# A change to a kernel

A Trainium2 kernel in raw Bass. Each change is traced through the code before it is run; then its result is given, and at the end why.

## The inputs

From the reference program:

~~~python
kernel_name = 'mk_conv_attn_hybrid_d2_conv_nhwc384_0b9d5f'
~~~

The reference program's inputs, by name, type and shape:

~~~text
x: float32 [8, 32, 32, 384]
L0_conv_qkv_w: float32 [384, 1152]
L0_conv_qkv_b: float32 [1152]
L0_conv_proj_w: float32 [384, 384]
L0_conv_proj_b: float32 [384]
L0_conv_rel_pos_h: float32 [63, 64]
L0_conv_rel_pos_w: float32 [63, 64]
L1_attn_Wq: float32 [384, 384]
L1_attn_Wk: float32 [384, 384]
L1_attn_Wv: float32 [384, 384]
L1_attn_Wo: float32 [384, 384]
L1_attn_bo: float32 [384]
L1_ffn_c_fc_1: float32 [1536, 32]
L1_ffn_c_fc_2: float32 [1, 12]
L1_ffn_c_proj_1: float32 [32, 1536]
L1_ffn_c_proj_2: float32 [12, 1]
~~~

## The kernel

This version passes the check below. Parts that the changes do not touch are left out, as marked.

~~~python
from contextlib import ExitStack
import concourse.bass as bass
from concourse import mybir
F32 = mybir.dt.float32
F16 = mybir.dt.float16
BF16 = mybir.dt.bfloat16
ALU = mybir.AluOpType
ACT = mybir.ActivationFunctionType
AX = mybir.AxisListType
P = 128
IMG = 32
T = IMG * IMG
NT = T // P
C = 384
NC_ = C // P
NH = 6
HD = 64
NPAIR = NH // 2
BANK = 512
NREL = 2 * IMG - 1
GC = 12
FF = 1536
NF = FF // P
FA, FB = 32, 12
SCALE = HD ** -0.5
MSCALE = 64.0
MASKED = -1.0e30
BETWEEN = {0: (0, 1), 1: (2,), 3: (3,)}
ROW_AFTER = 5
RING = 4
ROW_LEAD = 3
NORM_STEPS = (9, 23, 27)
LAG = 3
STORES = 32
VW = 2 * HD + 1
def slot(h):
    return (h % 2) * NPAIR + h // 2
def own(h):
    return slice(0, HD) if h % 2 == 0 else slice(HD, P)
def other(h):
    return slice(HD, P) if h % 2 == 0 else slice(0, HD)
def crows(h):
    return slice(0, HD + 1) if h % 2 == 0 else slice(0, P)
def mrow(h):
    return HD if h % 2 == 0 else 0
class Mem:
    def xin_hi(self, c, t0, t1):
        return self.xin[:, t0:t1, c * P:(c + 1) * P].bitcast(F16)[:, :, 0:P]
    def xin_lo(self, c, t0, t1):
        return self.xin[:, t0:t1, c * P:(c + 1) * P].bitcast(F16)[:, :, P:2 * P]
def allocate(nc, ctx, m):
    def sb(name, shape, dt):
        return ctx.enter_context(nc.sbuf_tensor(name, shape, dt))
# ... lines 54 to 82 left out
    m.qb = sb("qb", [P, NH, T], F16)
# ... lines 84 to 101 left out
    m.ps = ctx.enter_context(nc.psum_tensor("ps", [P, 8, BANK], F32))
class Prologue:
    NS = 5
    def __init__(self, nc, ctx, m, d, norm, qkv, stored):
# ... lines 106 to 122 left out
        self.loads = [ctx.enter_context(nc.semaphore(f"const_load{i}")) for i in range(self.NS)]
        names = ("ffn_in", "first_in", "rel_in", "biases_in", "hi_done", "lo_done", "ident_made", "group_made", "anti_made", "bv_made", "ka_made", "made",
                 "filled", "zeroed", "cp_mm", "cp_out", "c1_mm", "c1_hi", "c1_lo", "rel_mm", "rel_out", "rel_hi", "bias_hi", "bias_lo", "const_dve")
        self.s = {n: ctx.enter_context(nc.semaphore(f"const_{n}")) for n in names}
# ... lines 127 to 140 left out
    def weight_high(self, act, i):
        _, hi, _ = self.pieces[i]
        act.wait_ge(self.loads[i % self.NS], 16 * (i // self.NS + 1))
        self.nc.scalar.activation(hi, self.stage[i % self.NS], ACT.Copy).then_inc(self.s["hi_done"], 1)
    def weight_low(self, dve, i):
        _, hi, lo = self.pieces[i]
        dve.wait_ge(self.s["hi_done"], i + 1)
        self.nc.vector.tensor_tensor(lo, self.stage[i % self.NS], hi, ALU.subtract).then_inc(self.s["lo_done"], 1)
    def scalar(self, act):
        nc, m, d, s, norm, qkv = self.nc, self.m, self.d, self.s, self.norm, self.qkv
# ... lines 151 to 177 left out
    def vector(self, dve):
        nc, m, s, norm, qkv = self.nc, self.m, self.s, self.norm, self.qkv
        nc.vector.memset(m.kc[0:HD, NPAIR:NH, :], 0.0).then_inc(s["zeroed"], 1)
        nc.vector.memset(m.qc[0:HD, NPAIR:NH, :], 0.0)
        nc.vector.memset(m.kc[HD:HD + 1, 0:NPAIR, :], MSCALE)
        dve.wait_ge(s["zeroed"], 1)
        nc.vector.memset(m.kc[0:1, NPAIR:NH, :], MSCALE)
        for n in range(2 * NC_):
            dve.wait_ge(norm.s["copied"], norm.s.at("copied", n + 1))
            norm.stats(dve, n, n).then_inc(norm.s["stats"], 1)
            if n % 2 == 1:
# ... lines 189 to 234 left out
    def gpsimd(self, pool):
        nc, m, s, norm, qkv = self.nc, self.m, self.s, self.norm, self.qkv
        count = dict.fromkeys(("filled", "ident_made", "group_made", "anti_made", "bv_made", "ka_made", "made"), 0)
        def done(name):
            count[name] += 1
            pool.wait_ge(s[name], count[name])
        def fill(ap, value, made="filled"):
            nc.gpsimd.memset(ap, value).then_inc(s[made], 1)
            done(made)
        def carve(ap, op, fill_value, base, pattern, mult, made="filled"):
            nc.gpsimd.affine_select(out=ap, in_=ap, compare_op=op, fill=fill_value, base=base, pattern=pattern, channel_multiplier=mult).then_inc(s[made], 1)
            done(made)
# ... lines 247 to 279 left out
        for i in range(NPAIR):
            pool.wait_ge(qkv.s["lo"], qkv.s.at("lo", 2 * i + 2))
            for parity in range(2):
                qkv.turn(pool, 1, i, parity)
        pool.wait_ge(qkv.s["turned_lo"], qkv.s.at("turned_lo", NH))
        pool.wait_ge(s["biases_in"], 16 * 6)
    def tensor(self, pe):
# ... lines 287 to 316 left out
    def ready(self, pe):
        pe.wait_ge(self.s["lo_done"], len(self.pieces))
        pe.wait_ge(self.s["const_dve"], 1)
class Counters:
    def __init__(self, nc, ctx, prefix, **each):
        self.handles = {n: ctx.enter_context(nc.semaphore(f"{prefix}_{n}")) for n in each}
        self.each, self.image = each, 0
    def of(self, image):
        view = Counters.__new__(Counters)
        view.handles, view.each, view.image = self.handles, self.each, image
        return view
    def __getitem__(self, name):
        return self.handles[name]
    def at(self, name, n):
        return self.image * self.each[name] + n
def flat(ap):
    return ap.rearrange("p a b -> p (a b)")
def tiles(ap):
    return ap.rearrange("p (t q) -> p t q", q=P)
class Norm:
    COUNTS = dict(transposed=6, copied=6, stats=6, agg=3, mean_mm=1, mean_out=1, dev=2, dev2=1, var_mm=1, var_eps=1, rstd=1, shift=1,
                  normed=6, hi=6, lo=6)
    def __init__(self, nc, m, s):
        self.nc, self.m, self.s = nc, m, s
        self.mean_g, self.dev, self.tvar, self.veps, self.rstd, self.shift = (m.small[:, i, 0:NC_] for i in range(6))
    def held(self, n):
        return (self.m.hT, self.m.lT)[n % 2][:, NC_ - 1, :].bitcast(F32)
    def unit(self, n):
        c, hf = n // 2, n % 2
        return self.m.xin[:, 4 * hf:4 * hf + 4, c * P:(c + 1) * P]
    def transposes(self, pe, n, bank):
        c, hf = n // 2, n % 2
        for t in range(4 * hf, 4 * hf + 4):
            mm = self.nc.tensor.transpose(self.m.ps[:, bank, (t % 4) * P:(t % 4 + 1) * P], self.m.xin[:, t, c * P:(c + 1) * P], self.m.ident[:, :])
        return mm
    def copy(self, act, n, bank):
        self.nc.scalar.activation(self.unit(n), tiles(self.m.ps[:, bank, :]), ACT.Copy).then_inc(self.s["copied"], 1)
    def stats(self, dve, n, bank):
        return self.nc.vector.bn_stats(self.m.gstats[:, n % 2, :], self.m.ps[:, bank, :])
    def aggregate(self, dve, c):
        self.nc.vector.bn_aggr(self.m.gmv[:, c, :], self.m.gstats[:, :, :]).then_inc(self.s["agg"], 1)
        dve.wait_ge(self.s["agg"], self.s.at("agg", c + 1))
    def average(self, pe, bank, value):
        for i in range(NC_):
            near = [k for k in range(NC_) if abs(k - i) <= 1]
            for k in near:
                mm = self.nc.tensor.matmul(self.m.ps[:, bank, i:i + 1], self.m.group[:, k, i * P:(i + 1) * P], value(k),
                                           start=(k == near[0]), stop=(k == near[-1]))
        return mm
    def means(self, pe, bank):
        pe.wait_ge(self.s["agg"], self.s.at("agg", NC_))
        return self.average(pe, bank, lambda k: self.m.gmv[:, k, 0:1])
    def mean_out(self, dve, bank):
        return self.nc.vector.tensor_copy(self.mean_g, self.m.ps[:, bank, 0:NC_])
    def deviations(self, dve):
        nc, s, m = self.nc, self.s, self.m
        nc.vector.tensor_tensor(self.dev, m.gmv[:, :, 0], self.mean_g, ALU.subtract).then_inc(s["dev"], 1)
        dve.wait_ge(s["dev"], s.at("dev", 1))
        nc.vector.tensor_tensor(self.tvar, self.dev, self.dev, ALU.mult).then_inc(s["dev"], 1)
        dve.wait_ge(s["dev"], s.at("dev", 2))
        nc.vector.tensor_tensor(self.tvar, self.tvar, m.gmv[:, :, 1], ALU.add).then_inc(s["dev2"], 1)
    def variances(self, pe, bank):
        pe.wait_ge(self.s["dev2"], self.s.at("dev2", 1))
        return self.average(pe, bank, lambda k: self.tvar[:, k:k + 1])
    def eps(self, dve, bank):
        return self.nc.vector.tensor_scalar(self.veps, self.m.ps[:, bank, 0:NC_], 1e-5, None, ALU.add)
    def root(self, pool):
        self.nc.gpsimd.tensor_tensor(self.rstd, self.veps, self.m.minus_half[:, 0:NC_], ALU.pow).then_inc(self.s["rstd"], 1)
    def shifts(self, dve):
        dve.wait_ge(self.s["rstd"], self.s.at("rstd", 1))
        self.nc.vector.scalar_tensor_tensor(self.shift, self.mean_g, -1.0, self.rstd, ALU.mult, ALU.mult).then_inc(self.s["shift"], 1)
    def normalise(self, act, n):
        c, s = n // 2, self.s
        if n == 0:
            act.wait_ge(s["shift"], s.at("shift", 1))
        if n >= 2:
            act.wait_ge(s["lo"], s.at("lo", n - 1))
        self.nc.scalar.activation(tiles(self.held(n)), self.unit(n), ACT.Identity, scale=self.rstd[:, c:c + 1],
                                  bias=self.shift[:, c:c + 1]).then_inc(s["normed"], 1)
    def high(self, act, n):
        c, hf = n // 2, n % 2
        act.wait_ge(self.s["normed"], self.s.at("normed", n + 1))
        self.nc.scalar.activation(self.m.xin_hi(c, 4 * hf, 4 * hf + 4), tiles(self.held(n)), ACT.Copy).then_inc(self.s["hi"], 1)
    def low(self, pool, n):
        c, hf = n // 2, n % 2
        half = slice(4 * hf, 4 * hf + 4)
        pool.wait_ge(self.s["hi"], self.s.at("hi", n + 1))
        self.nc.gpsimd.tensor_tensor(self.m.xin_lo(c, 4 * hf, 4 * hf + 4), tiles(self.held(n)), self.m.xin_hi(c, 4 * hf, 4 * hf + 4),
                                     ALU.subtract).then_inc(self.s["lo"], 1)
class FirstNorm(Norm):
    COUNTS = dict(Norm.COUNTS, lo=3, lo_dve=3)
    def held(self, n):
        return (self.m.hT, self.m.lT)[n % 2][:, n // 2, :].bitcast(F32)
    def low_wait(self, eng, n):
        name = "lo" if n % 2 == 0 else "lo_dve"
        eng.wait_ge(self.s[name], self.s.at(name, n // 2 + 1))
    def normalise_dve(self, dve, n):
        c = n // 2
        self.nc.vector.tensor_scalar(tiles(self.held(n)), self.unit(n), self.rstd[:, c:c + 1], self.shift[:, c:c + 1],
                                     ALU.mult, ALU.add).then_inc(self.s["normed"], 1)
    def low(self, pool, n):
        self.subtract(pool, self.nc.gpsimd, n, "lo")
    def low_dve(self, dve, n):
        self.subtract(dve, self.nc.vector, n, "lo_dve")
    def subtract(self, eng, engine, n, name):
        c, hf = n // 2, n % 2
        half = slice(4 * hf, 4 * hf + 4)
        eng.wait_ge(self.s["hi"], self.s.at("hi", n + 1))
        engine.tensor_tensor(self.m.xin_lo(c, 4 * hf, 4 * hf + 4), tiles(self.held(n)), self.m.xin_hi(c, 4 * hf, 4 * hf + 4),
                             ALU.subtract).then_inc(self.s[name], 1)
    def ready(self, pe, c):
        for n in (2 * c, 2 * c + 1):
            self.low_wait(pe, n)
class Projections:
    COUNTS = (dict(mm=6, hi=12, lo=12, turned_hi=6, turned_lo=6, rel_mm=4, rel_hi=16, rel_lo=16, v_mm=8, v32=8, v_lo=8), dict(mm=6, hi=12, lo=12, v_mm=8, v32=8, v_lo=8))
    def __init__(self, nc, m, layer, s):
        self.nc, self.m, self.layer, self.s = nc, m, layer, s
        self.wh, self.wl = m.wqkv_hi[layer], m.wqkv_lo[layer]
        self.ka = m.ka0 if layer == 0 else m.qb
        self.copied = None
        self.order = (0, 1, 2, 3, 4, 5) if layer == 0 else (0, 3, 1, 4, 2, 5)
        self.bank = (4, 6, 2, 4, 2, 4) if layer == 0 else (0, 2, 4, 6, 0, 2)
        self.before = (0, 0, 0, 2, 6, 8) if layer == 0 else (0, 0, 0, 0, 2, 4)
    def high(self, k, t0, t1):
        return self.m.xin_hi(k, t0, t1) if self.layer == 0 else self.m.hT[:, k, t0 * P:t1 * P]
    def low(self, k, t0, t1):
        return self.m.xin_lo(k, t0, t1) if self.layer == 0 else self.m.lT[:, k, t0 * P:t1 * P]
    def out2(self, i):
        return flat(self.m.ps[:, self.bank[i]:self.bank[i] + 2, :])
    def pair_products(self, pe, i, input_ready=None, part=(0, 2 * 3 * NC_), channel_ready=None):
        nc, m, s = self.nc, self.m, self.s
        if self.before[i] and part[0] == 0:
            pe.wait_ge(s["lo"], s.at("lo", self.before[i]))
        steps = [(w, x, k) for k in range(NC_) for w, x in ((self.wh, self.high), (self.wh, self.low), (self.wl, self.high))]
        if input_ready is None:
            order = [(n, j) for n in range(len(steps)) for j in range(2)]
        else:
            order = [(n, j) for j in range(2) for n in range(len(steps))]
        for n, j in order[part[0]:part[1]]:
            w, x, k = steps[n]
            if input_ready is not None and n % 3 == 0:
                input_ready(pe, j, k)
            if channel_ready is not None and n % 3 == 0 and j == 0:
                channel_ready(pe, k)
            mm = nc.tensor.matmul(m.ps[:, self.bank[i] + j, :], w[:, k, self.order[i] * P:(self.order[i] + 1) * P], x(k, 4 * j, 4 * j + 4),
                                  start=(n == 0), stop=(n == len(steps) - 1))
        if part[1] == len(order):
            mm.then_inc(s["mm"], 1)
    def fill(self, pe, begin, end):
        each = 2 * 3 * NC_
        for i in range(begin // each, (end - 1) // each + 1):
            self.pair_products(pe, i, part=(max(begin - i * each, 0), min(end - i * each, each)))
    def pair_high(self, act, i, heads=(0, 1)):
        nc, m, s = self.nc, self.m, self.s
        act.wait_ge(s["mm"], s.at("mm", i + 1))
        f = self.order[i]
        for e in heads:
            h = 2 * (f % NPAIR) + e
            dst = m.qa if f < NPAIR else self.ka
            if self.layer == 0:
                nc.scalar.activation(dst[own(h), slot(h), :], self.out2(i)[own(h), :], ACT.Identity, bias=m.bqk[own(h), f:f + 1]).then_inc(s["hi"], 1)
            else:
                nc.scalar.activation(dst[own(h), slot(h), :], self.out2(i)[own(h), :], ACT.Copy).then_inc(s["hi"], 1)
    def pair_low(self, dve, i, heads=(0, 1)):
        nc, m, s, layer = self.nc, self.m, self.s, self.layer
        f = self.order[i]
        for e in heads:
            h = 2 * (f % NPAIR) + e
            is_q = f < NPAIR
            src = m.qa if is_q else self.ka
            if layer == 0:
                dst = m.qb[own(h), slot(h), :] if is_q else m.kc[own(h), slot(h), :]
            else:
                dst = m.qa[other(h), slot(h), :] if is_q else m.kc[own(h), slot(h), :]
            dve.wait_ge(s["hi"], s.at("hi", 2 * i + e + 1))
            if layer == 0:
                last = nc.vector.scalar_tensor_tensor(dst, self.out2(i)[own(h), :], m.bqk[own(h), f:f + 1], src[own(h), slot(h), :],
                                                      ALU.add, ALU.subtract)
            else:
                last = nc.vector.tensor_tensor(dst, self.out2(i)[own(h), :], src[own(h), slot(h), :], ALU.subtract)
            if is_q and self.copied is None:
                last = nc.vector.tensor_copy(m.qc[own(h), slot(h), :], src[own(h), slot(h), :])
            elif layer == 1:
                last = nc.vector.tensor_copy(self.ka[other(h), slot(h), :], src[own(h), slot(h), :])
            last.then_inc(s["lo"], 1)
    def copy_queries(self, sp, p):
        m, s = self.m, self.s
        sp.wait_ge(s["hi"], s.at("hi", 2 * p + 2))
        for h in (2 * p, 2 * p + 1):
            sp.dma_start(m.qc[own(h), slot(h), :], m.qa[own(h), slot(h), :]).then_inc(self.copied["queries"], 16)
    def turned(self, part, p, parity):
        src, dst = ((self.m.qa, self.m.hT), (self.m.qb, self.m.lT))[part]
        rows = own(parity)
        return (dst[rows, p, :].rearrange("p (w h) -> p w h", w=IMG),
                src[rows, parity * NPAIR + p, :].rearrange("p (h w) -> p w h", h=IMG))
    def turn(self, pool, part, p, parity):
        dst, src = self.turned(part, p, parity)
        self.nc.gpsimd.tensor_scalar(dst, src, 1.0, 0.0, ALU.mult, ALU.add).then_inc(self.s[("turned_hi", "turned_lo")[part]], 1)
    def turn_all(self, pool):
        s = self.s
        for p in range(NPAIR):
            pool.wait_ge(s["lo"], s.at("lo", 2 * p + 2))
            for part in range(2):
                for parity in range(2):
                    self.turn(pool, part, p, parity)
        pool.wait_ge(s["turned_lo"], s.at("turned_lo", NH))
    def rel_base(self, parity, axis):
        return (HD if parity == 0 else 0) + IMG * axis
    def rel_out(self, n):
        return self.m.ps[:, 2 * (1 - n % 2):2 * (1 - n % 2) + 2, :].rearrange("p k (i c) -> p (k i) c", c=P)[:, :, 0:NPAIR * IMG]
    def rel_products(self, pe, n):
        nc, m, s = self.nc, self.m, self.s
        if n >= 2:
            pe.wait_ge(s["rel_lo"], s.at("rel_lo", 4 * (n - 1)))
        if n == 0:
            pe.wait_ge(s["turned_hi"], s.at("turned_hi", NH))
            pe.wait_ge(s["turned_lo"], s.at("turned_lo", NH))
        for i in range(8):
            pos = 8 * n + i
            t0 = IMG - 1 - pos
            terms = ((m.rel_hi, m.qa, m.hT), (m.rel_hi, m.qb, m.lT), (m.rel_lo, m.qa, m.hT))
            for k, (r, q, turned) in enumerate(terms):
                for parity, axis in ((0, 0), (1, 0), (0, 1), (1, 1)):
                    rows = own(parity)
                    b = self.rel_base(parity, axis)
                    o = self.rel_out(n)[b:b + IMG, i, :].rearrange("p (s w) -> p s w", s=NPAIR)
                    x = q[rows, parity * NPAIR:(parity + 1) * NPAIR, :] if axis == 0 else turned[rows, :, :]
                    mm = nc.tensor.matmul(o, r[rows, axis, t0:t0 + IMG], x.rearrange("p s (a b) -> p s a b", a=IMG)[:, :, pos, :],
                                          start=(k == 0), stop=(k == 2), skip_group_check=True)
        mm.then_inc(s["rel_mm"], 1)
    def rel_views(self, r, buf):
        n, parity, axis = r // 4, r // 2 % 2, r % 2
        b = self.rel_base(parity, axis)
        src = self.rel_out(n)[b:b + IMG, :, :].rearrange("p i (s w) -> p i s w", s=NPAIR)
        full = buf[b:b + IMG, parity * NPAIR:(parity + 1) * NPAIR, :].rearrange("p s (h w) -> p s h w", h=IMG)
        if axis == 0:
            return src.rearrange("p i s w -> p s i w"), full[:, :, 8 * n:8 * n + 8, :]
        return src.rearrange("p i s h -> p s h i"), full[:, :, :, 8 * n:8 * n + 8]
    def rel_high(self, act, r):
        act.wait_ge(self.s["rel_mm"], self.s.at("rel_mm", r // 4 + 1))
        src, dst = self.rel_views(r, self.m.qa)
        self.nc.scalar.activation(dst, src, ACT.Copy).then_inc(self.s["rel_hi"], 1)
    def rel_low(self, dve, r):
        dve.wait_ge(self.s["rel_hi"], self.s.at("rel_hi", r + 1))
        src, hi = self.rel_views(r, self.m.qa)
        _, lo = self.rel_views(r, self.m.qb)
        self.nc.vector.tensor_tensor(lo, src, hi, ALU.subtract).then_inc(self.s["rel_lo"], 1)
    def v_products(self, pe, t, channels=range(NC_)):
        nc, m, s = self.nc, self.m, self.s
        if t == 0 and self.layer == 1:
            pe.wait_ge(s["lo"], s.at("lo", 8))
        if t >= 2:
            pe.wait_ge(s["v32"], s.at("v32", t - 1))
        steps = [(x, w, k) for k in range(NC_) for x, w in ((self.high, self.wh), (self.high, self.wl), (self.low, self.wh))]
        for n, (x, w, k) in enumerate(steps):
            if k not in channels:
                continue
            mm = nc.tensor.matmul(m.ps[:, 6 + t % 2, 0:C], flat_tile(x(k, t, t + 1)), w[:, k, 2 * C:3 * C],
                                  start=(n == 0), stop=(self.layer == 1 and n == len(steps) - 1))
        if channels[-1] < NC_ - 1:
            return
        if self.layer == 0:
            mm = nc.tensor.matmul(m.ps[:, 6 + t % 2, 0:C], m.ones16[:, :], m.bv16[:, :], start=False, stop=True)
        mm.then_inc(s["v_mm"], 1)
    def v_high(self, act, t):
        nc, m, s = self.nc, self.m, self.s
        act.wait_ge(s["v_mm"], s.at("v_mm", t + 1))
        nc.scalar.activation(m.v[:, t, :, 0:HD], m.ps[:, 6 + t % 2, 0:C].rearrange("p (h d) -> p h d", d=HD), ACT.Copy)
        nc.scalar.activation(m.o[:, t, :], m.ps[:, 6 + t % 2, 0:C], ACT.Copy).then_inc(s["v32"], 1)
    def v_low(self, pool, t):
        pool.wait_ge(self.s["v32"], self.s.at("v32", t + 1))
        self.nc.gpsimd.tensor_tensor(self.m.v[:, t, :, HD + 1:VW], self.m.o[:, t, :].rearrange("p (h d) -> p h d", d=HD), self.m.v[:, t, :, 0:HD],
                                     ALU.subtract).then_inc(self.s["v_lo"], 1)
def flat_tile(ap):
    return ap if len(ap.shape) == 2 else ap.rearrange("p t q -> p (t q)")
class Attention:
    COUNTS = (dict(scores=48, exp=48, hi=48, pl_dve=24, pl_pool=48, pv=48, use=116, free=116, combined=6, row=96, recip=12,
# ... lines 594 to 596 left out
    def __init__(self, nc, m, layer, s, proj, norm=None, next_in=None):
        self.nc, self.m, self.layer, self.s, self.proj, self.norm_, self.next_in = nc, m, layer, s, proj, norm, next_in
# ... lines 599 to 608 left out
        G = self.NG = len(self.groups)
# ... lines 610 to 642 left out
        self.index = {}
# ... lines 644 to 650 left out
    def even(self, i):
        return i % 2 == 0
    def wait_hi(self, eng, i):
        eng.wait_ge(self.s["hi"], self.s.at("hi", i + 1))
    def wait_lo(self, eng, i):
        eng.wait_ge(self.s["pl_pool"], self.s.at("pl_pool", i + 1))
        if not self.even(i):
            eng.wait_ge(self.s["pl_dve"], self.s.at("pl_dve", i // 2 + 1))
    def cols(self, i):
        hf, _, q0 = self.groups[i % self.NG]
        return (hf + 1) * BANK - q0
    def prologue_part(self, t):
        return self.prologue[self.beside_v[t]:self.beside_v[t + 1]]
    def early(self, i):
        return [u for u in self.uses_at[i][:2] if u[0] == "max" or u == ("row", 0)]
    def late(self, i):
        return self.uses_at[i][len(self.early(i)):]
    def bank(self, u):
        return self.banks[self.index[u]]
# ... lines 670 to 701 left out
    def score_tiles(self, pe, i):
# ... lines 703 to 721 left out
        if i == 0 and self.proj.copied:
            pe.wait_ge(self.proj.copied["queries"], self.proj.copied.at("queries", 16 * NH))
        if g == 0:
            pe.wait_ge(s["row"], s.at("row", 16 * (h + 1)))
# ... lines 726 to 777 left out
    def high_part(self, act, i):
        m, w = self.m, self.cols(i)
        act.wait_ge(self.s["exp"], self.s.at("exp", i + 1))
        if i >= RING:
            act.wait_ge(self.s["pv"], self.s.at("pv", i - RING + 1))
        self.nc.scalar.activation(m.ph[:, i % RING, :, 0:w], m.p32[:, i % RING, :, 0:w], ACT.Copy).then_inc(self.s["hi"], 1)
    def ot_high(self, act, u):
        _, c, hf = u
        act.wait_ge(self.s["use"], self.s.at("use", self.index[u] + 1))
        self.nc.scalar.activation(self.m.hT[:, c, hf * BANK:(hf + 1) * BANK], self.m.ps[:, self.bank(u), :], ACT.Copy).then_inc(self.s["ot_hi"], 1)
    def scalar(self, act):
        nc, m, s = self.nc, self.m, self.s
        for i in range(self.N):
# ... lines 791 to 796 left out
            for u in self.uses_at[i]:
                if u[0] == "ot":
                    self.ot_high(act, u)
                elif u[0] == "unit":
                    act.wait_ge(s["use"], s.at("use", self.index[u] + 1))
                    self.norm_.copy(act, u[1], self.bank(u))
            if i in self.norm_at:
# ... lines 804 to 809 left out
    def release(self, dve, u):
# ... lines 811 to 825 left out
        elif u[0] == "unit":
            n = u[1]
            dve.wait_ge(self.norm_.s["copied"], self.norm_.s.at("copied", n + 1))
            self.norm_.stats(dve, n, bank).then_inc(s["free"], 1)
            if n % 2 == 1:
# ... lines 831 to 846 left out
    def combine(self, dve, h):
        nc, m, s, both = self.nc, self.m, self.s, self.both
        dve.wait_ge(s["free"], s.at("free", self.index[("max", h, self.NTL - 1)] + 1))
        nc.vector.tensor_tensor(m.mxp[:, h % 2, 0, both], m.mxp[:, h % 2, 0, both], m.mxp[:, h % 2, 1, both], ALU.max).then_inc(s["combined"], 1)
    def low_part(self, eng, engine, i, sem, part):
        m, w = self.m, self.cols(i)
        self.wait_hi(eng, i)
        if i >= RING:
            eng.wait_ge(self.s["pv"], self.s.at("pv", i - RING + 1))
        engine.tensor_tensor(m.pl[:, i % RING, part, 0:w], m.p32[:, i % RING, part, 0:w], m.ph[:, i % RING, part, 0:w], ALU.subtract).then_inc(sem, 1)
# ... lines 857 to 885 left out
    def gpsimd(self, pool, beside):
        nc = self.nc
        for i in range(self.N):
            if beside:
                beside(pool, i)
            self.low_part(pool, nc.gpsimd, i, self.s["pl_pool"], slice(0, 2) if self.even(i) else 0)
            if ("variance",) in self.uses_at[i]:
                pool.wait_ge(self.s["free"], self.s.at("free", self.index[("variance",)] + 1))
                self.norm_.root(pool)
            if i in self.norm_at:
                self.norm_.low(pool, self.norm_at[i])
    def row_in(self, sp, h):
        m = self.m
        sp.wait_ge(self.s["free"], self.s.at("free", self.index[("row", h)] + 1))
        sp.dma_start(m.qc[mrow(h):mrow(h) + 1, slot(h), :].rearrange("p (a b) -> p a b", a=NT), m.rowt[:, :]).then_inc(self.s["row"], 16)
    def outputs_ready(self, eng, c, hf):
        eng.wait_ge(self.s["free"], self.s.at("free", self.index[("ot", c, hf)] + 1))
class OutProjection:
    BANKS = (0, 1, 2, 3, 6, 7, 0, 1)
    COUNTS = dict(biased=8, mm=8, added=8, stats=8, mv=8, eps=2, rstd=2, shift=2, normed=8)
    def __init__(self, nc, m, layer, s, attn, x_in=None):
        self.nc, self.m, self.layer, self.s, self.attn, self.x_in = nc, m, layer, s, attn, x_in
    def bias(self, pool, t):
        m = self.m
        self.nc.gpsimd.tensor_tensor(m.x[:, t, :], m.x[:, t, :], m.bo[self.layer][:, :].unsqueeze(1).broadcast_to([P, t.stop - t.start, C]),
                                     ALU.add).then_inc(self.s["biased"], t.stop - t.start)
    def bias_tiles(self, pool, i):
        if i == 3:
            pool.wait_ge(self.x_in, 16 * (self.s.image + 1))
        if i % 4 == 3 and i // 4 < NT:
            self.bias(pool, slice(i // 4, i // 4 + 1))
    def products(self, pe, t, channels):
        nc, m, a = self.nc, self.m, self.attn
        steps = [(x, w, k) for k in channels for x, w in ((m.hT, m.wo_hi[self.layer]), (m.hT, m.wo_lo[self.layer]), (m.lT, m.wo_hi[self.layer]))]
        if channels[0] == 0:
# ... lines 921 to 923 left out
            elif t < 6:
                pe.wait_ge(a.s["out"], a.s.at("out", 2 * NH))
            else:
                pe.wait_ge(self.s["added"], self.s.at("added", t - 5))
# ... lines 928 to 934 left out
    def between(self, pe):
        def work(step):
            for t in BETWEEN.get(step, ()):
                self.products(pe, t, range(NC_ - 1))
        return work
    def rest(self, pe):
        for t in range(NT):
            self.products(pe, t, [NC_ - 1] if t < 4 else range(NC_))
    def add(self, dve, t):
        nc, m, s = self.nc, self.m, self.s
        if t == 0:
            dve.wait_ge(s["biased"], s.at("biased", NT))
        dve.wait_ge(s["mm"], s.at("mm", t + 1))
        nc.vector.tensor_tensor(m.x[:, t, :], m.ps[:, self.BANKS[t], 0:C], m.x[:, t, :], ALU.add).then_inc(s["added"], 1)
    def statistics(self, dve, t):
        dve.wait_ge(self.s["added"], self.s.at("added", t + 1))
        self.nc.vector.bn_stats(self.m.stats[:, t, :], self.m.x[:, t, :]).then_inc(self.s["stats"], 1)
    def aggregate(self, dve, t):
        dve.wait_ge(self.s["stats"], self.s.at("stats", t + 1))
        self.nc.vector.bn_aggr(self.m.mv[:, t, :], self.m.stats[:, t, :]).then_inc(self.s["mv"], 1)
    def eps(self, dve, hf):
        dve.wait_ge(self.s["mv"], self.s.at("mv", 4 * (hf + 1)))
        t = slice(4 * hf, 4 * hf + 4)
        self.nc.vector.tensor_scalar(self.m.ln[:, 0, t], self.m.mv[:, t, 1], 1e-5, None, ALU.add).then_inc(self.s["eps"], 1)
    def root(self, pool, hf):
        t = slice(4 * hf, 4 * hf + 4)
        pool.wait_ge(self.s["eps"], self.s.at("eps", hf + 1))
        self.nc.gpsimd.tensor_tensor(self.m.ln[:, 1, t], self.m.ln[:, 0, t], self.m.minus_half[:, t], ALU.pow).then_inc(self.s["rstd"], 1)
    def shift(self, dve, hf):
        t = slice(4 * hf, 4 * hf + 4)
        dve.wait_ge(self.s["rstd"], self.s.at("rstd", hf + 1))
        self.nc.vector.scalar_tensor_tensor(self.m.ln[:, 2, t], self.m.mv[:, t, 0], -1.0, self.m.ln[:, 1, t], ALU.mult, ALU.mult).then_inc(self.s["shift"], 1)
    def norm(self, act, t, dst):
        act.wait_ge(self.s["shift"], self.s.at("shift", t // 4 + 1))
        self.nc.scalar.activation(dst[:, t, :], self.m.x[:, t, :], ACT.Identity, scale=self.m.ln[:, 1, t:t + 1],
                                  bias=self.m.ln[:, 2, t:t + 1]).then_inc(self.s["normed"], 1)
# ... lines 971 to 983 left out
    def gpsimd(self, pool):
        for hf in range(2):
            self.root(pool, hf)
class LayerNorm:
    BANKS = ((4, 5, 2), (3, 6, 7))
    COUNTS = dict(transposed=6, hi=6, lo=6)
    def __init__(self, nc, m, s, proj):
        self.nc, self.m, self.s, self.proj = nc, m, s, proj
    def tensor(self, pe, hf):
        m = self.m
        for c in range(NC_):
            if hf == 0 and c == 2:
                pe.wait_ge(self.proj.s["added"], self.proj.s.at("added", 3))
            for t in range(4 * hf, 4 * hf + 4):
                pe.wait_ge(self.proj.s["normed"], self.proj.s.at("normed", t + 1))
                mm = self.nc.tensor.transpose(m.ps[:, self.BANKS[hf][c], (t % 4) * P:(t % 4 + 1) * P], m.o[:, t, c * P:(c + 1) * P], m.ident[:, :])
            mm.then_inc(self.s["transposed"], 1)
    def high(self, act, hf, c):
        act.wait_ge(self.s["transposed"], self.s.at("transposed", 3 * hf + c + 1))
        self.nc.scalar.activation(self.m.hT[:, c, hf * BANK:(hf + 1) * BANK], self.m.ps[:, self.BANKS[hf][c], :], ACT.Copy).then_inc(self.s["hi"], 1)
    def scalar(self, act):
        for t in range(4):
            self.proj.norm(act, t, self.m.o)
        for c in range(NC_):
            self.high(act, 0, c)
        for t in range(4, NT):
            self.proj.norm(act, t, self.m.o)
        for c in range(NC_):
            self.high(act, 1, c)
    def low(self, dve, hf, c):
        half = slice(hf * BANK, (hf + 1) * BANK)
        dve.wait_ge(self.s["hi"], self.s.at("hi", 3 * hf + c + 1))
        self.nc.vector.tensor_tensor(self.m.lT[:, c, half], self.m.ps[:, self.BANKS[hf][c], :], self.m.hT[:, c, half], ALU.subtract).then_inc(self.s["lo"], 1)
    def vector(self, dve):
        for hf in range(2):
            for c in range(NC_):
                self.low(dve, hf, c)
    def ready(self, pe, j, k):
        pe.wait_ge(self.s["lo"], self.s.at("lo", 3 * j + k + 1))
class FeedForward:
    NHID = RING
    PAIRS = NF // 2
    BANKS = (6, 0)
    COUNTS = dict(scaled=8, summed=8, offset=2, x2=8, x2_t=2, x2_hi=4, x2_lo=2, up=12, act=12, each=6, o2=2, spread=2, widened=4, added=8)
    def __init__(self, nc, m, s, proj):
        self.nc, self.m, self.s, self.proj = nc, m, s, proj
        self.scaled = m.o
        self.x2 = m.ph[:, 0, 0, :].bitcast(F32).rearrange("p (t a) -> p t a", t=NT)
        self.stack = flat(m.ph[0:3 * FA, 1, :, :])
        self.o2 = flat(m.pl[:, 0:2, :, :].rearrange("p r a b -> p r (a b)")).bitcast(F32)
    def scale(self, pool, t):
        pool.wait_ge(self.proj.s["added"], self.proj.s.at("added", t + 1))
        self.nc.gpsimd.tensor_tensor(self.scaled[:, t, :].rearrange("p (a b) -> p a b", b=FB), self.m.x[:, t, :].rearrange("p (a b) -> p a b", b=FB),
                                     self.m.cf2[:, :].unsqueeze(1).broadcast_to([P, FA, FB]), ALU.mult).then_inc(self.s["scaled"], 1)
    def sum(self, dve, t):
        dve.wait_ge(self.s["scaled"], self.s.at("scaled", t + 1))
        self.nc.vector.reduce_sum(self.x2[:, t, :], self.scaled[:, t, :].rearrange("p (a b) -> p a b", b=FB), AX.X).then_inc(self.s["summed"], 1)
    def norm(self, dve, hf):
        nc, m, s = self.nc, self.m, self.s
        half = slice(4 * hf, 4 * hf + 4)
        self.proj.shift(dve, hf)
        dve.wait_ge(self.proj.s["shift"], self.proj.s.at("shift", hf + 1))
        nc.vector.tensor_scalar(m.ln[:, 2, half], m.ln[:, 2, half], m.f2sum[:, 0:1], None, ALU.mult).then_inc(s["offset"], 1)
        dve.wait_ge(s["summed"], s.at("summed", 4 * (hf + 1)))
        dve.wait_ge(s["offset"], s.at("offset", hf + 1))
        for t in range(4 * hf, 4 * hf + 4):
            nc.vector.tensor_scalar(self.x2[:, t, :], self.x2[:, t, :], m.ln[:, 1, t:t + 1], m.ln[:, 2, t:t + 1], ALU.mult, ALU.add).then_inc(s["x2"], 1)
# ... lines 1051 to 1067 left out
    def x2_transposes(self, pe, hf):
        for t in range(4 * hf, 4 * hf + 4):
            pe.wait_ge(self.s["x2"], self.s.at("x2", t + 1))
            mm = self.nc.tensor.transpose(self.m.ps[0:FA, hf, (t % 4) * P:(t % 4 + 1) * P], self.x2[:, t, :], self.m.ident[:, :])
        mm.then_inc(self.s["x2_t"], 1)
    def x2_high(self, act, hf):
        half = slice(hf * BANK, (hf + 1) * BANK)
        act.wait_ge(self.s["x2_t"], self.s.at("x2_t", hf + 1))
        self.nc.scalar.activation(self.stack[0:FA, half], self.m.ps[0:FA, hf, :], ACT.Copy).then_inc(self.s["x2_hi"], 1)
        act.wait_ge(self.s["x2_hi"], self.s.at("x2_hi", 2 * hf + 1))
        self.nc.scalar.activation(self.stack[2 * FA:3 * FA, half], self.stack[0:FA, half], ACT.Copy).then_inc(self.s["x2_hi"], 1)
    def x2_low(self, dve, hf):
        half = slice(hf * BANK, (hf + 1) * BANK)
        dve.wait_ge(self.s["x2_hi"], self.s.at("x2_hi", 2 * hf + 1))
        self.nc.vector.tensor_tensor(self.stack[FA:2 * FA, half], self.m.ps[0:FA, hf, :], self.stack[0:FA, half], ALU.subtract).then_inc(self.s["x2_lo"], 1)
    def up(self, pe, i):
        m, s = self.m, self.s
        hf, f = i // self.PAIRS, 2 * (i % self.PAIRS)
        if i == 0:
            pe.wait_ge(s["x2_lo"], s.at("x2_lo", 2))
            pe.wait_ge(s["x2_hi"], s.at("x2_hi", 4))
        else:
            pe.wait_ge(s["act"], s.at("act", i))
        for j in range(2):
            mm = self.nc.tensor.matmul(m.ps[:, j, :], m.c1[:, (f + j) * P:(f + j + 1) * P], self.stack[:, hf * BANK:(hf + 1) * BANK],
                                       start=True, stop=True)
        mm.then_inc(s["up"], 1)
    def table(self, act):
        self.nc.scalar.activation(self.m.idle[:, :], self.m.f2sum[:, :], ACT.Gelu)
    def gelu(self, act, i):
        act.wait_ge(self.s["up"], self.s.at("up", i + 1))
        if i >= self.NHID and i % 2 == 0:
            act.wait_ge(self.s["each"], self.s.at("each", (i - self.NHID) // 2 + 1))
        self.nc.scalar.activation(self.m.p32[:, i % self.NHID, :, :], self.m.ps[:, 0:2, :], ACT.Gelu).then_inc(self.s["act"], 1)
    def down(self, pe, n):
        m, s = self.m, self.s
        hf, f = 2 * n // self.PAIRS, 4 * n % NF
        pe.wait_ge(s["act"], s.at("act", 2 * n + 2))
        for q in range(4):
            mm = self.nc.tensor.matmul(m.ps[q * FA:(q + 1) * FA, 6 + hf, :], m.cp[:, f + q, :], m.p32[:, (2 * n + q // 2) % self.NHID, q % 2, :],
                                       start=(f == 0), stop=(f == NF - 4), skip_group_check=True)
        mm.then_inc(s["each"], 1)
    def o2_out(self, dve, hf):
        dve.wait_ge(self.s["each"], self.s.at("each", self.PAIRS // 2 * (hf + 1)))
        self.nc.vector.tensor_copy(self.o2[:, hf * BANK:(hf + 1) * BANK], self.m.ps[:, 6 + hf, :]).then_inc(self.s["o2"], 1)
    def spread(self, pe, hf):
        pe.wait_ge(self.s["o2"], self.s.at("o2", hf + 1))
        if hf == 1:
            pe.wait_ge(self.s["act"], self.s.at("act", 2 * self.PAIRS))
        for t in range(4 * hf, 4 * hf + 4):
            mm = self.nc.tensor.matmul(self.m.ps[:, self.BANKS[hf], t % 4 * FA:(t % 4 + 1) * FA], self.o2[:, t * P:(t + 1) * P], self.m.spread[:, :], start=True, stop=True)
        mm.then_inc(self.s["spread"], 1)
    def widened(self, n):
        buf = self.m.ph if n % 2 == 0 else self.m.pl
        return flat(buf[:, 2:4, :, :].rearrange("p r a b -> p r (a b)")).bitcast(F32)[:, 0:2 * C].rearrange("p (t a b) -> p t a b", t=2, b=FB)
    def widen(self, dve, n):
        hf, t = n // 2, 2 * (n % 2)
        dve.wait_ge(self.s["spread"], self.s.at("spread", hf + 1))
        if hf == 1:
            dve.wait_ge(self.s["added"], self.s.at("added", 2 * (n - 1)))
        y = self.m.ps[:, self.BANKS[hf], t * FA:(t + 2) * FA].rearrange("p (t a) -> p t a", a=FA)
        self.nc.vector.tensor_tensor(self.widened(n), y.unsqueeze(3).broadcast_to([P, 2, FA, FB]),
                                     self.m.cp2[:, :].unsqueeze(1).unsqueeze(1).broadcast_to([P, 2, FA, FB]), ALU.mult).then_inc(self.s["widened"], 1)
    def add(self, pool, n):
        pool.wait_ge(self.s["widened"], self.s.at("widened", n + 1))
        x = self.m.x[:, 2 * n:2 * n + 2, :]
        self.nc.gpsimd.tensor_tensor(x, self.widened(n).rearrange("p t a b -> p t (a b)"), x, ALU.add).then_inc(self.s["added"], 2)
    def store(self, sp, out_ap, stored):
        for hf in range(2):
            t = slice(4 * hf, 4 * hf + 4)
            sp.wait_ge(self.s["added"], self.s.at("added", 4 * (hf + 1)))
            sp.dma_start(out_ap[:, t, :], self.m.x[:, t, :]).then_inc(stored, 16)
class Dram:
    pass
class Image:
    pass
def build(nc, x, qkv_w, qkv_b, proj_w, proj_b, rel_h, rel_w, wq, wk, wv, wo, bo, c_fc_1, c_fc_2, c_proj_1, c_proj_2, out):
    d = Dram()
    d.qkv_w, d.qkv_b, d.proj_w, d.proj_b, d.rel_h, d.rel_w = qkv_w, qkv_b, proj_w, proj_b, rel_h, rel_w
    d.wq, d.wk, d.wv, d.wo, d.bo = wq, wk, wv, wo, bo
    d.c_fc_1, d.c_fc_2, d.c_proj_1, d.c_proj_2 = c_fc_1, c_fc_2, c_proj_1, c_proj_2
    images = x.shape[0]
    d.x_tiles = x.rearrange("b h w c -> b (h w) c").rearrange("b (t p) c -> b p t c", p=P)
    out_tiles = out.rearrange("b h w c -> b (h w) c").rearrange("b (t p) c -> b p t c", p=P)
    with ExitStack() as ctx:
        m = Mem()
        allocate(nc, ctx, m)
        stored = ctx.enter_context(nc.semaphore("stored"))
        x_in = ctx.enter_context(nc.semaphore("x_in"))
        next_in = ctx.enter_context(nc.semaphore("next_in"))
        first_s = Counters(nc, ctx, "first", **FirstNorm.COUNTS)
        norm_s = Counters(nc, ctx, "gn", **Norm.COUNTS)
        qkv0_s, qkv1_s = (Counters(nc, ctx, f"qkv{n}", **Projections.COUNTS[n]) for n in range(2))
        attn0_s, attn1_s = (Counters(nc, ctx, f"attn{n}", **Attention.COUNTS[n]) for n in range(2))
        proj0_s, proj1_s = (Counters(nc, ctx, f"proj{n}", **OutProjection.COUNTS) for n in range(2))
        ln_s = Counters(nc, ctx, "ln", **LayerNorm.COUNTS)
        ff_s = Counters(nc, ctx, "ff", **FeedForward.COUNTS)
        copies_s = Counters(nc, ctx, "copies", queries=16 * NH)
        work = []
        for b in range(images):
            w = Image()
            w.norm = Norm(nc, m, norm_s.of(b - 1)) if b else FirstNorm(nc, m, first_s)
            w.qkv0 = Projections(nc, m, 0, qkv0_s.of(b))
            if b:
                w.qkv0.copied = copies_s.of(b - 1)
            if b == 0:
                w.qkv0.bank, w.qkv0.before = (6, 4, 2, 0, 4, 2), (0, 0, 0, 0, 4, 6)
            w.with_v = ((0,), (1,), (2,), (3,), (), (), (), ()) if b else ((), (), (0,), (1,), (2,), (3,), (), ())
            work.append(w)
        for b, w in enumerate(work):
            w.next = work[b + 1] if b + 1 < images else None
            w.attn0 = Attention(nc, m, 0, attn0_s.of(b), w.qkv0, w.next.norm if w.next else None, next_in)
            w.proj0 = OutProjection(nc, m, 0, proj0_s.of(b), w.attn0, x_in)
            w.ln = LayerNorm(nc, m, ln_s.of(b), w.proj0)
            w.qkv1 = Projections(nc, m, 1, qkv1_s.of(b))
            w.attn1 = Attention(nc, m, 1, attn1_s.of(b), w.qkv1)
            w.proj1 = OutProjection(nc, m, 1, proj1_s.of(b), w.attn1)
            w.ff = FeedForward(nc, m, ff_s.of(b), w.proj1)
        prologue = Prologue(nc, ctx, m, d, work[0].norm, work[0].qkv0, stored)
        REL_ORDER = list(range(16))
        RELS = 16
        PAIRS = 2 * NPAIR
        EACH = 6 * NC_
        FILL = (0, 5, 5, 5, 5, 5, 5, 5, 5, 5, 5, 4)
        HIGHS = (1, 2, 4, 5, 8, 9, 11, 11)
        SPREADS = (7, 8, 9, 10)
        SECOND = 10
        def tensor(pe, w, before):
            qkv0, attn0, proj0, ln, qkv1, attn1, proj1, ff = w.qkv0, w.attn0, w.proj0, w.ln, w.qkv1, w.attn1, w.proj1, w.ff
            for t in range(NT - 1):
                if not before or t > 0:
                    qkv0.v_products(pe, t)
                for n in w.with_v[t]:
                    if n == 0:
                        pe.wait_ge(qkv0.s["lo"], qkv0.s.at("lo", 2 * PAIRS))
                    if before and n == 1:
                        pe.wait_ge(before.ff.s["widened"], before.ff.s.at("widened", 4))
                    qkv0.rel_products(pe, n)
                if t == 5 and not before:
                    prologue.ready(pe)
                if t == 5:
                    pe.wait_ge(qkv0.s["rel_lo"], qkv0.s.at("rel_lo", RELS - 2))
                for u in attn0.prologue_part(t):
                    attn0.use(pe, u)
            def beside_row():
                qkv0.v_products(pe, NT - 1)
                pe.wait_ge(qkv0.s["rel_lo"], qkv0.s.at("rel_lo", RELS))
            attn0.tensor(pe, proj0.between(pe), beside_row)
            proj0.rest(pe)
            ln.tensor(pe, 0)
            qkv1.pair_products(pe, 0, ln.ready, (0, EACH // 2))
            ln.tensor(pe, 1)
            qkv1.pair_products(pe, 1, ln.ready, (0, EACH // 2))
            for i in range(2):
                qkv1.pair_products(pe, i, ln.ready, (EACH // 2, EACH))
            for i in range(2, PAIRS):
                qkv1.pair_products(pe, i)
            for t in range(NT):
                qkv1.v_products(pe, t)
                if t == 3:
                    pe.wait_ge(qkv1.s["lo"], qkv1.s.at("lo", 2 * PAIRS))
                for u in attn1.prologue_part(t):
                    attn1.use(pe, u)
# ... lines 1231 to 1245 left out
            for i in range(2 * ff.PAIRS):
                ff.up(pe, i)
                if FILL[i] and w.next:
                    after.fill(pe, 3 * EACH + sum(FILL[:i]), 3 * EACH + sum(FILL[:i + 1]))
                if i >= 3 and i % 2 == 1:
                    if i == 3 and w.next:
                        pe.wait_ge(after.s["lo"], after.s.at("lo", 4))
                    ff.down(pe, i // 2 - 1)
# ... lines 1254 to 1262 left out
        def scalar(act, w):
            qkv0, attn0, ln, qkv1, attn1, ff = w.qkv0, w.attn0, w.ln, w.qkv1, w.attn1, w.ff
            for t in range(NT):
                qkv0.v_high(act, t)
# ... lines 1267 to 1273 left out
            for t in range(NT):
                qkv1.v_high(act, t)
            attn1.scalar(act)
            ff.table(act)
# ... lines 1278 to 1283 left out
            for i in range(2 * ff.PAIRS):
                ff.gelu(act, i)
                for n in range(len(HIGHS)):
                    if HIGHS[n] == i and w.next:
                        w.next.qkv0.pair_high(act, 2 + n // 2, (n % 2,))
        def vector(dve, w):
            qkv0, attn0, proj0, ln, qkv1, attn1, ff = w.qkv0, w.attn0, w.proj0, w.ln, w.qkv1, w.attn1, w.ff
            for r in REL_ORDER[:-2]:
                qkv0.rel_low(dve, r)
            for u in attn0.prologue:
                attn0.release(dve, u)
            def after_row():
                for r in REL_ORDER[-2:]:
                    qkv0.rel_low(dve, r)
# ... lines 1298 to 1300 left out
            for i in range(PAIRS):
                qkv1.pair_low(dve, i)
            for u in attn1.prologue:
                attn1.release(dve, u)
            attn1.vector(dve)
            ff.input(dve)
            def low(i, heads=(0, 1)):
                if w.next:
                    w.next.qkv0.pair_low(dve, i, heads)
# ... lines 1310 to 1314 left out
            ff.o2_out(dve, 0)
            low(4, (0,))
            ff.widen(dve, 0)
            ff.widen(dve, 1)
            low(4, (1,))
            low(5, (0,))
            ff.o2_out(dve, 1)
            low(5, (1,))
            ff.widen(dve, 2)
            ff.widen(dve, 3)
        def gpsimd(pool, w):
            qkv0, attn0, proj0, qkv1, attn1, proj1, ff = w.qkv0, w.attn0, w.proj0, w.qkv1, w.attn1, w.proj1, w.ff
            for t in range(NT):
                qkv0.v_low(pool, t)
            attn0.gpsimd(pool, proj0.bias_tiles)
            proj0.gpsimd(pool)
            pool.wait_ge(proj0.s["normed"], proj0.s.at("normed", NT))
            proj1.bias(pool, slice(0, NT))
            for t in range(NT):
                qkv1.v_low(pool, t)
            attn1.gpsimd(pool, None)
            for t in range(NT):
                ff.scale(pool, t)
                if t == 4:
                    proj1.root(pool, 0)
            proj1.root(pool, 1)
            if w.next:
                w.next.qkv0.turn_all(pool)
            for n in range(4):
                ff.add(pool, n)
        def sync(sp, b, w):
            sp.wait_ge(stored, (b + 1) * STORES)
            sp.dma_start(m.x[:, :, :], d.x_tiles[b]).then_inc(x_in, 16)
            w.attn0.row_in(sp, 0)
            if w.next:
                sp.wait_ge(w.qkv0.s["v_mm"], w.qkv0.s.at("v_mm", NT))
                sp.dma_start(m.xin[:, :, :], d.x_tiles[b + 1]).then_inc(next_in, 16)
            for h in range(1, NH):
                w.attn0.row_in(sp, h)
            for h in range(NH):
                w.attn1.row_in(sp, h)
            if w.next:
                for p in range(NPAIR):
                    w.next.qkv0.copy_queries(sp, p)
            w.ff.store(sp, out_tiles[b], stored)
        with nc.Block() as block:
            @block.tensor
            def _(pe):
                prologue.tensor(pe)
                for b, w in enumerate(work):
                    tensor(pe, w, work[b - 1] if b else None)
            @block.scalar
            def _(act):
                prologue.scalar(act)
                for w in work:
                    scalar(act, w)
            @block.vector
            def _(dve):
                prologue.vector(dve)
                for w in work:
                    vector(dve, w)
            @block.gpsimd
            def _(pool):
                prologue.gpsimd(pool)
                for w in work:
                    gpsimd(pool, w)
            @block.sync
            def _(sp):
                prologue.sync(sp)
                for b, w in enumerate(work):
                    sync(sp, b, w)
                sp.wait_ge(stored, (images + 1) * STORES)
_INS = ['x', 'L0_conv_qkv_w', 'L0_conv_qkv_b', 'L0_conv_proj_w', 'L0_conv_proj_b', 'L0_conv_rel_pos_h', 'L0_conv_rel_pos_w',
        'L1_attn_Wq', 'L1_attn_Wk', 'L1_attn_Wv', 'L1_attn_Wo', 'L1_attn_bo', 'L1_ffn_c_fc_1', 'L1_ffn_c_fc_2', 'L1_ffn_c_proj_1',
        'L1_ffn_c_proj_2']
def kernel(**inputs):
    import numpy as _np
    import concourse.bacc as _bacc
    from concourse import mybir as _mybir
# ... lines 1394 to 1396 left out
    for name in _INS:
        a = _np.ascontiguousarray(inputs[name])
        arrays[f"in_{name}"] = a
        args.append(nc.dram_tensor(f"in_{name}", a.shape, _mybir.dt.from_np(a.dtype), kind="ExternalInput").ap())
    args.append(nc.dram_tensor("out", inputs["x"].shape, _mybir.dt.float32, kind="ExternalOutput").ap())
# ... lines 1402 to 1404 left out
~~~

## The check

Each version is built for the chip and then run in the instruction-level simulator with its race detector on. The run must end, and the outputs must be finite and agree with the reference within bounds. A version can fail by a data race, a semaphore race, a deadlock, NaN or inf, wrong values, a read of memory that it has not written, or a refusal by the build. The simulator fills memory that was never written with NaN and refuses most reads of bytes that still belong to an earlier tile.

## Change 1, to the kernel above

~~~diff
--- before.py
+++ after.py
@@ -496,12 +496,12 @@
                 last = nc.vector.tensor_tensor(dst, self.out2(i)[own(h), :], src[own(h), slot(h), :], ALU.subtract)
             if is_q and self.copied is None:
                 last = nc.vector.tensor_copy(m.qc[own(h), slot(h), :], src[own(h), slot(h), :])
-            elif layer == 1:
+            elif layer == 1 and not is_q:
                 last = nc.vector.tensor_copy(self.ka[other(h), slot(h), :], src[own(h), slot(h), :])
             last.then_inc(s["lo"], 1)
     def copy_queries(self, sp, p):
         m, s = self.m, self.s
-        sp.wait_ge(s["hi"], s.at("hi", 2 * p + 2))
+        sp.wait_ge(s["hi"], s.at("hi", 2 * self.order.index(p) + 2))
         for h in (2 * p, 2 * p + 1):
             sp.dma_start(m.qc[own(h), slot(h), :], m.qa[own(h), slot(h), :]).then_inc(self.copied["queries"], 16)
     def turned(self, part, p, parity):
@@ -1162,6 +1162,7 @@
         proj0_s, proj1_s = (Counters(nc, ctx, f"proj{n}", **OutProjection.COUNTS) for n in range(2))
         ln_s = Counters(nc, ctx, "ln", **LayerNorm.COUNTS)
         ff_s = Counters(nc, ctx, "ff", **FeedForward.COUNTS)
+        copies1_s = Counters(nc, ctx, "copies1", queries=16 * NH)
         copies_s = Counters(nc, ctx, "copies", queries=16 * NH)
         work = []
         for b in range(images):
@@ -1180,6 +1181,7 @@
             w.proj0 = OutProjection(nc, m, 0, proj0_s.of(b), w.attn0, x_in)
             w.ln = LayerNorm(nc, m, ln_s.of(b), w.proj0)
             w.qkv1 = Projections(nc, m, 1, qkv1_s.of(b))
+            w.qkv1.copied = copies1_s.of(b)
             w.attn1 = Attention(nc, m, 1, attn1_s.of(b), w.qkv1)
             w.proj1 = OutProjection(nc, m, 1, proj1_s.of(b), w.attn1)
             w.ff = FeedForward(nc, m, ff_s.of(b), w.proj1)
@@ -1351,6 +1353,8 @@
                 sp.dma_start(m.xin[:, :, :], d.x_tiles[b + 1]).then_inc(next_in, 16)
             for h in range(1, NH):
                 w.attn0.row_in(sp, h)
+            for p in range(NPAIR):
+                w.qkv1.copy_queries(sp, p)
             for h in range(NH):
                 w.attn1.row_in(sp, h)
             if w.next:
~~~

### Trace

1. The diff, hunk by hunk.
 - `pair_low`: the second branch becomes `elif layer == 1 and not is_q`. It touches DVE writes of `m.qc` and `self.ka`, and semaphore `lo`.
 - `copy_queries`: the `hi` threshold uses `self.order.index(p)`.
 - `build`: new Counters `copies1` with one semaphore, `copies1_queries`, 96 per image.
 - `build`: `w.qkv1.copied = copies1_s.of(b)`.
 - `sync`: three `w.qkv1.copy_queries(sp, p)` calls after the attn0 rows and before the attn1 rows. Each issues two DMAs from `m.qa` to `m.qc`.

2. Which branch does each head take in layer 1? With `copied` set, `is_q and self.copied is None` is false. For f=0 (q), the new `elif` is false too, so `last` is the `tensor_tensor` into `m.qa[other(h), slot(h), :]`, which carries `lo`. For f=3 (k), the `elif` holds and `self.ka[other(h)]` is copied as before. Without `not is_q` a q pair would have overwritten key rows with queries. `lo` still gets one increment per head, 12 per image, so `at("lo", 2 * PAIRS)` is met.

3. Are the `hi` thresholds right? Layer 1 order is (0, 3, 1, 4, 2, 5). For p=0, index 0 gives `hi` 2; for p=1, index 2 gives 6; for p=2, index 4 gives 10. `pair_high` at i=0, 2, 4 writes f=0, 1, 2, heads (0,1), (2,3), (4,5), and its increments are numbers 2i+1 and 2i+2. These are exactly the heads copied. The old 2p+2 would have given 4 and 6, with p=1 waiting on k pair i=1 only. Layer 0 order is the identity for p<3, so its thresholds stay 2, 4, 6. The layer 1 call lines of `scalar` are left out; `pair_low` waits on the same numbering, 2i+e+1.

4. Do the new DMAs overwrite `qc` while attn0 still reads it? `hi` follows `act.wait_ge(s["mm"], ...)`, and that `mm` rides on a layer 1 matmul issued after `attn0.tensor`. The Trainium skill's TensorE page says matmuls start and complete in program order, so attn0's score reads are done. The rows written are `own(h)`: 0:64 for even heads and 64:128 for odd ones. Rows 64 and 0 (`mrow`) belong to `row_in`, so there is no overlap. The zeroed rows 0:64 of odd slots are untouched.

5. Does anything change `qa` under the DMA read? DVE writes `qa[other(h), slot(h)]`, the opposite partitions of that slot. The next image's `pair_high` into `qa[own]` waits for its own `mm`, a product that must follow attn1's use of `qa` on PE. PE passes attn1's wait for the copies first, so the reads have landed.

6. Who now orders the copy before attn1's read? `score_tiles` has `if i == 0 and self.proj.copied:` and waits for `at("queries", 16 * NH)`. For image b that is 96b+96; six DMAs of 16 give 96 per image. `Counters` defines `__getitem__` but no `__len__`, so the object is true. Only the full total is awaited, which fits the skill's DMA warning that intermediate values on a shared semaphore say nothing about which transfer landed. Image b+1's copies follow work behind image b's wait, so early increments cannot fill it.

7. Does some earlier attn1 access read `qc`? `prologue_part` uses run on PE before i=0. Their operands are in `use`, which is left out. The printed `qc` synchronisation for DMA copies is solely the i == 0 wait, and image 1's layer 0 already runs its prologue uses before that wait with DMA-copied queries. That suggests the maxima read `qa` and the key buffer, but the layer 1 operands remain unseen.

8. Can SP's new position block? Before it stands `row_in` for attn0 head 5, and then `hi` up to 10, all produced without any of this image's new copies. PE then waits for the queries and for row 16, and SP issues the rows after the copies. The release for attn1 row 0 comes from prologue work on PE and DVE, ahead of the score wait. No cycle forms.

9. Are the operands legal? The transfer is a 64-partition f16 SBUF-to-SBUF copy on SP with no cast, the same shape as layer 0's. One extra semaphore stays below the 256 on the core, of which some are reserved: the printed names total roughly 150. SBUF does not grow.

10. Weighing: no fault is found on the printed lines. The riskiest new access is PE's attn1 read of `qc` after a DMA instead of a DVE copy; it is closed by the i == 0 wait on 96b+96. The remaining doubt is the hidden `use`. The forecast is that the version passes.

Verdict before the run: it passes the check (chance of passing: 88 in 100).

### Result

The version passed the check. It also gave the right result on a Trainium2 chip.

## Why change 1 passed

A near version failed with a data race:

~~~text
RaceCondition: Single-core race (core 0)
WRITE(qb) without proper synchronization with prior op WRITE(qb) which is DVE instruction #295, but this WRITE is only synchronized with DVE instructions through #293.
Prior Instruction I-41059 : DVE TensorCopy out=[dt.float16@qb_set+393216:[[6144, 64], [1, 1024]]] in=[dt.float16@qa_set:[[6144, 64], [1, 1024]]]  update:S[qkv1_lo]++1
Current Instruction I-41065 : DVE TensorCopy out=[dt.float16@qb_set+393216:[[6144, 64], [1, 1024]]] in=[dt.float16@qb_set:[[6144, 64], [1, 1024]]]  update:S[qkv1_lo]++1
~~~

From that version to this one:

~~~diff
--- before.py
+++ after.py
@@ -497,5 +497,5 @@
             if is_q and self.copied is None:
                 last = nc.vector.tensor_copy(m.qc[own(h), slot(h), :], src[own(h), slot(h), :])
-            elif layer == 1:
+            elif layer == 1 and not is_q:
                 last = nc.vector.tensor_copy(self.ka[other(h), slot(h), :], src[own(h), slot(h), :])
             last.then_inc(s["lo"], 1)
~~~

The near version broke in the layer 1 branch of `pair_low`. Once `w.qkv1.copied` is set, `is_q and self.copied is None` is false for queries, so they fall through to the next branch. With a bare `elif layer == 1:`, they also copy `qa` into `self.ka`, which is `qb` in layer 1.

The near version's message names that pair. I-41059 copies `qa` into `qb_set+393216`, and I-41065 copies `qb_set` into the same bytes. Since 393216 = 64 × 6144, the target is partitions 64 up in slot 0, head 0's `other` rows. The layer 1 order (0, 3, 1, 4, 2, 5) puts query pair 0 just before key pair 3. Between the two DVE writes the only waits are on `hi`, raised by ScalarE, so the later write is synchronised through DVE #293 and not #295. Per the Trainium skill's VectorE page, the DRAIN is no data-visibility fence.

`elif layer == 1 and not is_q:` leaves the key copy as the only copy into those rows. In the kernel before the change, `copied` was `None` for layer 1 and the first branch took the queries.

The moved `qc` write is kept right by `self.order.index(p)`, giving `hi` 2, 6 and 10, and by PE's wait for 16 × 6 = 96 per image before attn1's first read of `qc`.

The trace in hindsight. The forecast was right. Step 2 decided it, together with steps 3 and 6 on the copies.

Step 2 is false in "a q pair would have overwritten key rows with queries". The query pair is i=0 and its key pair i=1, so in program order the key copy comes second and overwrites the queries. The fault is two unordered DVE writes, as the message prints.

The counts recompute: `lo` 12, `hi` 2, 6 and 10, queries 96. Step 7 rested on the left-out `use` and `beside_v`, and steps 5 and 8 partly on left-out Attention and build lines. The simulator pass settles those doubts for this run in the simulator, and the correct output on a chip is separate evidence.

To carry over. When a flag that guards an early branch is newly set for a layer, follow the excluded case into the next `elif`, and check what it writes and whether a wait orders that write against the next write by the same engine.
